# Transformer layer with latent rotary attention and top-1 mixture of experts

A Trainium2 kernel in raw Bass, and a series of changes to it. Each change is traced through the code, then its result is given.

The five engine programs sit in one block and are ordered by semaphores alone. After normalisation, query and key values are split into bf16 parts and stacked in `q_stack` and `k_stack`, with the negated row maxima added as three further rows. Attention runs in eight halves, m = 2 * g + c: the tensor engine writes scores to banks 0 and 1, the scalar engine exponentiates them into `probs`, the weighted sums gather in bank 6 + c, and `acc_sb` takes those sums, `rden` the reciprocal denominators and `attn` the normalised result. The router gives each token one expert, tokens are scattered into `sorted_x`, and 15 tiles of 128 rows pass through expert weights chosen by `tile_exp_i`. Counts that must hold before the first half are seeded by small copies on the scalar engine, memsets on the GPSIMD engine and two matmuls on the tensor engine.

## The inputs

The reference program's inputs, by name, type and shape:

~~~text
L0_attn_hidden_states: float32 [1, 1024, 256]
L0_attn_Wq_down: float32 [64, 256]
L0_attn_bq_down: float32 [64]
L0_attn_Wkv_down: float32 [64, 256]
L0_attn_bkv_down: float32 [64]
L0_attn_Wq_up: float32 [128, 64]
L0_attn_bq_up: float32 [128]
L0_attn_Wk_up: float32 [128, 64]
L0_attn_bk_up: float32 [128]
L0_attn_Wv_up: float32 [256, 64]
L0_attn_bv_up: float32 [256]
L0_attn_Wo: float32 [256, 256]
L0_attn_bo: float32 [256]
L0_ffn_router_w: float32 [8, 256]
L0_ffn_gate_up_proj: float32 [8, 256, 1024]
L0_ffn_down_proj: float32 [8, 512, 256]
L0_ffn_shared_gate_w: float32 [256, 512]
L0_ffn_shared_up_w: float32 [256, 512]
L0_ffn_shared_down_w: float32 [512, 256]
~~~

## The kernel

This version passes the check below. Parts that the changes do not touch are left out, as marked.

~~~python
from contextlib import ExitStack
import numpy as np
import concourse.bass as bass
from concourse import mybir
F32 = mybir.dt.float32
BF16 = mybir.dt.bfloat16
I32 = mybir.dt.int32
ALU = mybir.AluOpType
ACT = mybir.ActivationFunctionType
AX = mybir.AxisListType
P = 128
T, H = 1024, 256
NH, HD, LAT = 16, 16, 64
E, F = 8, 512
EPS = 1e-5
NT = T // P
KH, KF = H // P, F // P
GH = 4
NG = NH // GH
HALF = T // 2
STRIP = P // GH
PARTS_Q = (0, 0, 1, 1, 0, 2)
PARTS_K = (0, 1, 0, 1, 2, 0)
KROWS = len(PARTS_Q) * HD
ROWS = KROWS + 3
TILES = T // P + E - 1
GU = 2 * F
WEXP = KH * GU + KF * H
Q_WORDS = 2 * NH * HALF // 2
K_WORDS = NH * T // 2
STACKS_AT = (E // 2) * WEXP
ARENA = STACKS_AT + Q_WORDS + K_WORDS
def build_kernel(nc, x, lat_w, lat_b, up_w, up_b, v_w, v_b, rope_c, rope_s, router_w, sgu_w, sdn_w,
# ... lines 34 to 36 left out
    with ctx:
        def sb(name, shape, dt=F32):
            return ctx.enter_context(nc.sbuf_tensor(name, shape, dt))
        def sem(name):
            return ctx.enter_context(nc.semaphore(name))
        ps = ctx.enter_context(nc.psum_tensor("ps", [P, 8, 512], F32))
        part_dram = [nc.dram_tensor(f"parts_{s}", [3, 2, P, T], BF16, kind="Internal").ap() for s in "qk"]
        sorted_x = nc.dram_tensor("sorted_x", [TILES * P, H], F32, kind="Internal").ap()
        sorted_y = nc.dram_tensor("sorted_y", [TILES * P, H], F32, kind="Internal").ap()
        arena = sb("arena", [P, ARENA])
        resid = sb("resid", [P, NT, H])
        xn = sb("xn", [P, NT, H])
        v_all = sb("v_all", [P, NG, NT, GH, HD])
        v_group = sb("v_group", [P, NT, GH, STRIP])
        probs = sb("probs", [P, 2, GH, HALF])
        attn = sb("attn", [P, NG, T])
        hid = sb("hid", [P, KF, T])
        acc_sb = sb("acc_sb", [P, 2, HALF])
        rden = sb("rden", [P, 2, HALF])
        cst = sb("cst", [P, 2 * P + 3 * 64 + TILES * E])
        ident_bf = sb("ident_bf", [P, P], BF16)
        before_bf = sb("before_bf", [P, P], BF16)
        ones_bf = sb("ones_bf", [P, P], BF16)
        lat_bias = sb("lat_bias", [P, 1])
        up_bias = sb("up_bias", [P, 4])
        stats = sb("stats", [P, NT, 6])
        mv = sb("mv", [P, NT, 2])
        veps = sb("veps", [P, NT])
        minus_half = sb("minus_half", [P, NT])
        rstd = sb("rstd", [P, NT])
        token_pool = sb("token_pool", [P, 2])
        wait_slot = sb("wait_slot", [P, 1])
        token_act = sb("token_act", [P, 4])
        negmax = sb("negmax", [P, 2, GH * 4])
        split1 = sb("split1", [P, GH * 4])
        split2 = sb("split2", [P, GH * 4])
        negmax_parts = sb("negmax_parts", [P, P], BF16)
        negmax_rows = sb("negmax_rows", [3 * GH * 4, P], BF16)
        tile_exp_i = sb("tile_exp_i", [P, TILES], I32)
        dest_i = sb("dest_i", [P, NT], I32)
        esc = sb("esc", [P, NT])
        esc1 = sb("esc1", [P, NT])
        score = sb("score", [P, NT])
        def words(at, n):
            return arena[:, at:at + n]
        q_stack = words(STACKS_AT, Q_WORDS).bitcast(BF16).rearrange("p (c h t) -> p c h t", c=2, h=NH)
        k_stack = words(STACKS_AT + Q_WORDS, K_WORDS).bitcast(BF16).rearrange("p (h t) -> p h t", h=NH)
        exp_w = words(0, E * WEXP).rearrange("p (e n) -> p e n", e=E)
        at = 0
        def temp(n):
            nonlocal at
            at += n
            return words(at - n, n)
        cos_t, sin_t = temp(T), temp(T)
# ... lines 91 to 111 left out
        tiles_of, start_of, end_of = temp(E), temp(E), temp(E)
        cmpj = temp(TILES * E).rearrange(te, e=E)
        tile_exp = temp(TILES)
        assert at <= STACKS_AT, at
        v_words = v_all[:, :, :, :, :].rearrange("p g t j d -> p (g t j d)")
# ... lines 117 to 136 left out
        earlier = cst[:, c0 + 128:c0 + 192].rearrange("p (e m) -> p e m", e=E)
        tile_no = cst[:, c0 + 192:c0 + 192 + TILES * E].rearrange("p (j e) -> p j e", j=TILES)
        x_in = [sem(f"x_in{i}") for i in range(4)]
        consts_in, latw_in, upw_in, rope_in = sem("consts_in"), sem("latw_in"), sem("upw_in"), sem("rope_in")
        vw_in, router_in, sgu_in, tail_in = sem("vw_in"), sem("router_in"), sem("sgu_in"), sem("tail_in")
        stats_ready, mv_ready, veps_ready = sem("stats_ready"), sem("mv_ready"), sem("veps_ready")
        rstd_ready, half_set = sem("rstd_ready"), sem("half_set")
        xn_ready, xt_psum, xt_ready_a, xt_ready_v = sem("xn_ready"), sem("xt_psum"), sem("xt_ready_a"), sem("xt_ready_v")
        casts_ready, ones_ready = sem("casts_ready"), sem("ones_ready")
        lat_psum, lat_ready = sem("lat_psum"), sem("lat_ready")
        up_psum, up_read, qk_ready = sem("up_psum"), sem("up_read"), sem("qk_ready")
# ... lines 148 to 150 left out
        stacks_in = [sem(f"stacks_in{i}") for i in range(3)]
        v_psum, v_ready = sem("v_psum"), sem("v_ready")
        lgt_psum, lgt_ready, lg_psum, lg_ready = sem("lgt_psum"), sem("lgt_ready"), sem("lg_psum"), sem("lg_ready")
        route_step, onehot_ready, rank_psum, ranks_ready = sem("route_step"), sem("onehot_ready"), sem("rank_psum"), sem("ranks_ready")
        top_ready, esc_ready, score_ready, dest_ready = sem("top_ready"), sem("esc_ready"), sem("score_ready"), sem("dest_ready")
        scaled_ready, zero_set, zeros_in, scattered = sem("scaled_ready"), sem("zero_set"), sem("zeros_in"), sem("scattered")
        bias_added = sem("bias_added")
        gu_psum, gu_read, up_copied, hid_ready = sem("gu_psum"), sem("gu_read"), sem("up_copied"), sem("hid_ready")
        max_scores, max_read = sem("max_scores"), sem("max_read")
        split_step, negmax_split, negmax_turned = sem("split_step"), sem("negmax_split"), sem("negmax_turned")
        negmax_copied, negmax_in = sem("negmax_copied"), sem("negmax_in")
        scores_psum, probs_ready, probs_used = sem("scores_psum"), sem("probs_ready"), sem("probs_used")
# ... lines 163 to 168 left out
        tile_ht_psum, tile_ht_ready, tile_y_psum = sem("tile_ht_psum"), sem("tile_ht_ready"), sem("tile_y_psum")
        tile_y_ready, tile_out = sem("tile_y_ready"), sem("tile_out")
        gathered_in, final_ready, stored = sem("gathered_in"), sem("final_ready"), sem("stored")
        x_dram = x.rearrange("(t p) d -> p t d", p=P)
        out_dram = out.rearrange("(t p) d -> p t d", p=P)
        def q_part(a, g, c):
            rows = slice((g % 2) * GH * HD, (g % 2 + 1) * GH * HD)
            return part_dram[0][a, g // 2, rows, c * HALF:(c + 1) * HALF].rearrange("(h d) t -> d h t", d=HD)
        def k_part(a, g):
            rows = slice((g % 2) * GH * HD, (g % 2 + 1) * GH * HD)
            return part_dram[1][a, g // 2, rows, :].rearrange("(h d) t -> d h t", d=HD)
        block = ctx.enter_context(nc.Block())
        @block.sync
        def _(sp):
# ... lines 183 to 186 left out
            sp.dma_start(lat_bias[:, :], lat_b).then_inc(latw_in, 16)
            sp.dma_start(up_wt, up_w).then_inc(upw_in, 16)
            sp.dma_start(up_bias[:, :], up_b).then_inc(upw_in, 16)
            sp.dma_start(k_stack[KROWS:ROWS, :, :], one_rows).then_inc(upw_in, 16)
            sp.dma_start(router_t, router_w.rearrange("(p k) e -> p k e", k=KH)).then_inc(router_in, 16)
            for i in range(4):
# ... lines 193 to 201 left out
            for n, groups in enumerate(((0,), (1,), (2, 3))):
                for g in groups:
                    hs = slice(GH * g, GH * g + GH)
                    for b in range(len(PARTS_Q)):
                        rows = slice(HD * b, HD * b + HD)
# ... lines 207 to 211 left out
            sp.wait_ge(bias_added, NT)
            sp.wait_ge(dest_ready, 1)
            for e in range(E // 2):
                sp.dma_start(exp_w[:, e, 0:KH * GU], gate_up[e].rearrange("(p k) n -> p (k n)", k=KH)).then_inc(exp_low_in, 16)
                sp.dma_start(exp_w[:, e, KH * GU:], down[e].rearrange("(p k) n -> p (k n)", k=KF)).then_inc(exp_low_in, 16)
            def negmax_load(m, g, c):
                sp.wait_ge(negmax_copied, m + 1)
                for a in range(3):
                    sp.dma_start(q_stack[KROWS + a:KROWS + a + 1, c, bass.ds(GH * g, GH), :].rearrange("p h t -> p (h t)"),
                                 negmax_rows[16 * a:16 * a + 16, :]).then_inc(negmax_in, 16)
            negmax_load(0, 0, 0)
            with sp.Fori(0, NG - 1) as g:
                negmax_load(2 * g + 1, g, 1)
                negmax_load(2 * g + 2, g + 1, 0)
# ... lines 226 to 235 left out
            sp.dma_start(tile_x, sorted_x[0:P, :]).then_inc(tile_in, 16)
            with sp.Fori(1, TILES) as i:
                sp.wait_ge(tile_turned, i)
                sp.dma_start(tile_x, sorted_x[bass.ds(i * P, P), :]).then_inc(tile_in, 16)
# ... lines 240 to 244 left out
        def _(act):
# ... lines 246 to 274 left out
            nc.scalar.activation(esc[:, :], top, ACT.Exp, scale=-1.0).then_inc(esc_ready, 1)
            act.wait_ge(zeros_in, 16)
            for u in range(8):
                b = 0 if u % 2 == 0 else 6
# ... lines 279 to 285 left out
            def negmax_copy(m, c):
                act.wait_ge(negmax_turned, m + 1)
                act.wait_ge(negmax_in, 48 * m)
                nc.scalar.copy(negmax_rows[:, :], ps[0:48, 6 + c, 0:64].bitcast(BF16)).then_inc(negmax_copied, 1)
            act.wait_ge(negmax_turned, 1)
            nc.scalar.copy(negmax_rows[:, :], ps[0:48, 6, 0:64].bitcast(BF16)).then_inc(negmax_copied, 1)
            act.wait_ge(hid_ready, 8)
            for i, token in enumerate((probs_ready, probs_ready, acc_read, acc_read)):
                nc.scalar.copy(token_act[:, i:i + 1], esc[:, 0:1]).then_inc(token, 1)
            def half(g, c, negmax):
                m = 2 * g + c
                for kt in range(NT):
                    step = NT * m + kt
                    for j in range(GH):
                        act.wait_ge(scores_psum, GH * step + j + 1)
                        if j == 0:
                            act.wait_ge(probs_used, step + 1)
                        nc.scalar.activation(probs[:, kt % 2, j, :], ps[:, j % 2, :], ACT.Exp,
                                             scale=HD ** -0.5).then_inc(probs_ready, 1)
                    if kt == 3 and negmax:
                        negmax_copy(m + 1, 1 - c)
                act.wait_ge(probs_used, 2 + NT * (m + 1))
                act.wait_ge(attn_ready, m + 1)
                nc.scalar.copy(acc_sb[:, c, :], ps[:, 6 + c, :]).then_inc(acc_read, 1)
            with act.Fori(0, NG - 1) as g:
                half(g, 0, True)
                half(g, 1, True)
            half(NG - 1, 0, True)
            half(NG - 1, 1, False)
            def evacuate(i):
                act.wait_ge(tile_gu_psum, i + 1)
                nc.scalar.activation(tile_gate, ps[:, 0, :], ACT.Silu).then_inc(tile_gate_ready, 1)
            def down_out(i):
                act.wait_ge(tile_y_psum, i + 1)
                act.wait_ge(tile_out, 16 * i)
                nc.scalar.copy(tile_y, ps[:, 5, 0:H]).then_inc(tile_y_ready, 1)
                act.wait_ge(tile_y_ready, i + 1)
                act.dma_start(sorted_y[bass.ds(i * P, P), :], tile_y).then_inc(tile_out, 16)
            def ht_copy(i):
                act.wait_ge(tile_ht_psum, i + 1)
                nc.scalar.copy(tile_ht, ps[:, 3, :].rearrange("p (k t) -> p k t", k=KF)).then_inc(tile_ht_ready, 1)
            evacuate(0)
            ht_copy(0)
            with act.Fori(1, TILES) as i:
                evacuate(i)
                down_out(i - 1)
                ht_copy(i)
            down_out(TILES - 1)
        @block.vector
        def _(dve):
            nc.vector.memset(negmax_parts[:, :], 0.0).then_inc(casts_ready, 1)
            dve.wait_ge(consts_in, 16)
            nc.vector.tensor_copy(ident_bf[:, :], ident).then_inc(casts_ready, 1)
            nc.vector.tensor_copy(before_bf[:, :], before).then_inc(casts_ready, 1)
            for hf in range(2):
                for t in range(4 * hf, 4 * hf + 4):
                    if t % 2 == 0:
                        dve.wait_ge(x_in[t // 2], 16)
                    nc.vector.bn_stats(stats[:, t, :], resid[:, t, :]).then_inc(stats_ready, 1)
                for t in range(4 * hf, 4 * hf + 4):
                    dve.wait_ge(stats_ready, t + 1)
                    nc.vector.bn_aggr(mv[:, t, :], stats[:, t, :]).then_inc(mv_ready, 1)
                dve.wait_ge(mv_ready, 4 * hf + 4)
                nc.vector.tensor_scalar(veps[:, 4 * hf:4 * hf + 4], mv[:, 4 * hf:4 * hf + 4, 1], EPS, None,
                                        ALU.add).then_inc(veps_ready, 1)
            for hf in range(2):
                dve.wait_ge(rstd_ready, hf + 1)
                for t in range(4 * hf, 4 * hf + 4):
                    nc.vector.tensor_scalar(xn[:, t, :], resid[:, t, :], mv[:, t, 0:1], rstd[:, t:t + 1],
                                            ALU.subtract, ALU.mult).then_inc(xn_ready, 1)
            for hf in range(2):
                dve.wait_ge(xt_psum, 2 * hf + 2)
                nc.vector.tensor_copy(x_t[:, 1, hf * HALF:(hf + 1) * HALF], ps[:, 2 * hf + 1, :]).then_inc(xt_ready_v, 1)
            dve.wait_ge(upw_in, 48)
            dve.wait_ge(rope_in, 32)
            for i in range(4):
                s, c = i % 2, i // 2
                b = 4 * c + 2 * s
                tt = slice(c * HALF, (c + 1) * HALF)
                dve.wait_ge(up_psum, i + 1)
                if i >= 1:
                    dve.wait_ge(high_ready, i)
                nc.vector.tensor_scalar(qk_f[:, 0, :], ps[:, b, :], up_bias[:, 2 * s:2 * s + 1], None, ALU.add)\
                    .then_inc(rot_step, 1)
                nc.vector.scalar_tensor_tensor(rot_a, ps[:, b, :], up_bias[:, 2 * s:2 * s + 1], cos_t[:, tt],
                                               ALU.add, ALU.mult).then_inc(rot_step, 1)
                nc.vector.scalar_tensor_tensor(rot_b, ps[:, b + 1, :], up_bias[:, 2 * s + 1:2 * s + 2], sin_t[:, tt],
                                               ALU.add, ALU.mult).then_inc(up_read, 1)
                dve.wait_ge(rot_step, 2 * i + 2)
                dve.wait_ge(up_read, i + 1)
                nc.vector.tensor_tensor(qk_f[:, 1, :], rot_a, rot_b, ALU.add).then_inc(qk_ready, 1)
                dve.wait_ge(high_ready, i + 1)
                nc.vector.tensor_tensor(res1, qk_f, parts[:, i % 2, 0], ALU.subtract).then_inc(res1_ready, 1)
                dve.wait_ge(mid_ready, i + 1)
                if i >= 1:
                    dve.wait_ge(low_ready, i)
                nc.vector.tensor_tensor(res2, res1, parts[:, i % 2, 1], ALU.subtract).then_inc(res2_ready, 1)
            dve.wait_ge(vw_in, 48)
            for t in range(NT):
                dve.wait_ge(v_psum, 2 * (t // 2) + 2)
                nc.vector.tensor_tensor(v_all[:, :, t, :, :],
                                        ps[:, t // 2, (t % 2) * H:(t % 2) * H + H].rearrange("p (g j d) -> p g j d", g=NG, j=GH),
                                        v_bias.rearrange("p (g j d) -> p g j d", g=NG, j=GH), ALU.add).then_inc(v_ready, 1)
            steps = 0
            def route(ins):
                nonlocal steps
                steps += 1
                ins.then_inc(route_step, 1)
                dve.wait_ge(route_step, steps)
            dve.wait_ge(lg_psum, NT)
            route(nc.vector.tensor_copy(lg, ps[:, 6, 0:NT * E].rearrange("p (t e) -> p t e", t=NT)))
            nc.vector.tensor_reduce(top, lg, AX.X, ALU.max).then_inc(top_ready, 1)
            dve.wait_ge(top_ready, 1)
            route(nc.vector.tensor_tensor(pick, lg, top.unsqueeze(2).to_broadcast([P, NT, E]), ALU.is_equal))
            route(nc.vector.tensor_tensor(pick2, pick, weight_of, ALU.mult))
            route(nc.vector.tensor_reduce(pickmax, pick2, AX.X, ALU.max))
            route(nc.vector.tensor_tensor(onehot, pick2, pickmax.unsqueeze(2).to_broadcast([P, NT, E]), ALU.is_equal))
# ... lines 403 to 416 left out
            route(nc.vector.tensor_tensor(end_of, start_of, tiles_of, ALU.add))
            route(nc.vector.tensor_tensor(cmpj, end_of.unsqueeze(1).to_broadcast([P, TILES, E]), tile_no, ALU.is_le))
            route(nc.vector.tensor_reduce(tile_exp, cmpj, AX.X, ALU.add))
            route(nc.vector.tensor_scalar(tile_exp_i[:, :], tile_exp, float(E - 1), None, ALU.min))
            route(nc.vector.tensor_tensor(pick, passed[:, 0:NT, :], ranks[:, 0, :, :], ALU.add))
            route(nc.vector.scalar_tensor_tensor(pick2, start_of.unsqueeze(1).to_broadcast([P, NT, E]), float(P),
                                                 pick, ALU.mult, ALU.add))
            route(nc.vector.tensor_tensor(pick, pick2, onehot, ALU.mult))
            route(nc.vector.tensor_reduce(dest, pick, AX.X, ALU.add))
            nc.vector.tensor_copy(dest_i[:, :], dest).then_inc(dest_ready, 1)
            def row_max(n, c, i):
                dve.wait_ge(max_scores, n + 1)
                nc.vector.tensor_reduce(negmax[:, c, i:i + 1], ps[:, 2 + 2 * (i % 2):4 + 2 * (i % 2), :], AX.XY,
                                        ALU.max, negate=True).then_inc(max_read, 1)
            def negmax_cut(m, c):
                src = negmax[:, c, :]
                dve.wait_ge(max_read, 16 * (m + 1))
                dve.wait_ge(negmax_turned, m)
                nc.vector.tensor_copy(negmax_parts[:, 0:16], src).then_inc(split_step, 1)
                dve.wait_ge(split_step, 4 * m + 1)
                nc.vector.tensor_tensor(split1[:, :], src, negmax_parts[:, 0:16], ALU.subtract).then_inc(split_step, 1)
                dve.wait_ge(split_step, 4 * m + 2)
                nc.vector.tensor_copy(negmax_parts[:, 16:32], split1[:, :]).then_inc(split_step, 1)
                dve.wait_ge(split_step, 4 * m + 3)
                nc.vector.tensor_tensor(split2[:, :], split1[:, :], negmax_parts[:, 16:32], ALU.subtract).then_inc(split_step, 1)
                dve.wait_ge(split_step, 4 * m + 4)
                nc.vector.tensor_copy(negmax_parts[:, 32:48], split2[:, :]).then_inc(negmax_split, 1)
            for i in range(16):
                row_max(i, 0, i)
            negmax_cut(0, 0)
            for i in range(16):
                row_max(16 + i, 1, i)
            def half(g, c, maxima, negmax_next):
                m = 2 * g + c
                if negmax_next:
                    negmax_cut(m + 1, 1 - c)
                if maxima:
                    for i in range(16):
                        row_max(16 * (m + 2) + i, c, i)
                dve.wait_ge(acc_read, m + 3)
                nc.vector.memset(wait_slot[:, :], 0.0)
                nc.vector.stream_shuffle(rden[:, c, :], acc_sb[:, c, :], [HD] * STRIP).then_inc(den_ready, 1)
                dve.wait_ge(den_ready, m + 1)
                nc.vector.reciprocal(rden[:, c, :], rden[:, c, :]).then_inc(rden_ready, 1)
            with dve.Fori(0, NG - 1) as g:
                half(g, 0, True, True)
                half(g, 1, True, True)
            half(NG - 1, 0, False, True)
            half(NG - 1, 1, False, False)
            for t in range(NT):
                dve.wait_ge(token_psum, t + 1)
                nc.vector.tensor_tensor(resid[:, t, :], ps[:, 6 + t % 2, 0:H], resid[:, t, :], ALU.add).then_inc(token_summed, 1)
            def xt_copy(i):
                dve.wait_ge(tile_turned, i + 1)
                nc.vector.tensor_copy(tile_xt, ps[:, 2, 0:H].rearrange("p (k t) -> p k t", k=KH)).then_inc(tile_xt_ready, 1)
            def gate_up_product(i):
                dve.wait_ge(tile_gate_ready, i + 1)
                nc.vector.tensor_tensor(tile_h, ps[:, 1, :], tile_gate, ALU.mult).then_inc(tile_h_ready, 1)
            xt_copy(0)
            with dve.Fori(0, TILES - 1) as i:
                dve.wait_ge(tile_gu_psum, i + 1)
                xt_copy(i + 1)
                gate_up_product(i)
            gate_up_product(TILES - 1)
            for t in range(NT):
                dve.wait_ge(gathered_in, 16 * NT)
# ... lines 483 to 485 left out
        def _(pool):
            nc.gpsimd.memset(minus_half[:, :], -0.5).then_inc(half_set, 1)
            nc.gpsimd.memset(probs_w[:, 0:H], 0.0).then_inc(zero_set, 1)
            nc.gpsimd.memset(ones_bf[:, :], 1.0).then_inc(ones_ready, 1)
            pool.wait_ge(half_set, 1)
            for hf in range(2):
                pool.wait_ge(veps_ready, hf + 1)
                nc.gpsimd.tensor_tensor(rstd[:, 4 * hf:4 * hf + 4], veps[:, 4 * hf:4 * hf + 4],
                                        minus_half[:, 4 * hf:4 * hf + 4], ALU.pow).then_inc(rstd_ready, 1)
            nc.gpsimd.memset(v_group[:, :, :, :], 1.0).then_inc(ones_ready, 1)
            pool.wait_ge(zero_set, 1)
            pool.dma_start(sorted_x.rearrange("(i p) d -> p i d", p=P),
                           probs_w[:, 0:H].unsqueeze(1).to_broadcast([P, TILES, H])).then_inc(zeros_in, 16)
            pool.wait_ge(vw_in, 48)
            for t in range(NT):
                pool.wait_ge(xn_ready, t + 1)
                nc.gpsimd.tensor_tensor(resid[:, t, :], resid[:, t, :], out_bias, ALU.add).then_inc(bias_added, 1)
            pool.wait_ge(v_ready, NT)
            pool.wait_ge(ones_ready, 2)
            for kt in range(NT):
                nc.gpsimd.tensor_copy(v_group[:, kt, :, 0:HD], v_all[:, 0, kt, :, :]).then_inc(vg_ready, 1)
            pool.wait_ge(score_ready, 1)
            pool.wait_ge(xt_psum, 4)
            for t in range(NT):
                nc.gpsimd.tensor_scalar(xn[:, t, :], xn[:, t, :], score[:, t:t + 1], None, ALU.mult).then_inc(scaled_ready, 1)
            pool.wait_ge(zeros_in, 16)
            for u in range(8):
                fc, c = u % 4, u // 4
                pool.wait_ge(gu_read, 2 * u + 2)
                nc.gpsimd.tensor_tensor(hid[:, fc, c * HALF:(c + 1) * HALF], sh_gate[u % 2], sh_up[u % 2], ALU.mult)\
                    .then_inc(hid_ready, 1)
            pool.wait_ge(dest_ready, 1)
            pool.wait_ge(scaled_ready, NT)
            for t in range(NT):
                pool.indirect_dma_start(out=sorted_x[:, :], out_offset=bass.IndirectOffsetOnAxis(ap=dest_i[:, t:t + 1], axis=0),
                                        in_=xn[:, t, :], in_offset=None).then_inc(scattered, 16)
            for i in range(2):
                nc.gpsimd.memset(token_pool[:, i:i + 1], 0.0).then_inc(attn_ready, 1)
            def half(g, c, refill):
                m = 2 * g + c
                if refill:
                    for kt in range(NT):
                        pool.wait_ge(probs_used, 2 + NT * m + kt + 1)
                        nc.gpsimd.tensor_copy(v_group[:, kt, :, 0:HD], v_all[:, bass.ds(g + 1, 1), kt, :, :].rearrange("p o j d -> p (o j) d"))\
                            .then_inc(vg_ready, 1)
                pool.wait_ge(rden_ready, m + 1)
                nc.gpsimd.tensor_tensor(attn[:, bass.ds(g, 1), c * HALF:(c + 1) * HALF].rearrange("p o t -> p (o t)"),
                                        acc_sb[:, c, :], rden[:, c, :], ALU.mult).then_inc(attn_ready, 1)
            with pool.Fori(0, NG - 1) as g:
                half(g, 0, False)
                half(g, 1, True)
            half(NG - 1, 0, False)
            half(NG - 1, 1, False)
            pool.wait_ge(tile_out, 16 * TILES)
            pool.wait_ge(token_psum, NT)
            for t in range(NT):
                pool.indirect_dma_start(out=gathered[:, t, :], out_offset=None, in_=sorted_y[:, :],
                                        in_offset=bass.IndirectOffsetOnAxis(ap=dest_i[:, t:t + 1], axis=0)).then_inc(gathered_in, 16)
        @block.tensor
        def _(pe):
# ... lines 546 to 553 left out
            for c in range(2):
# ... lines 555 to 559 left out
                last.then_inc(lat_psum, 1)
            pe.wait_ge(upw_in, 48)
            for i in range(4):
                s, c = i % 2, i // 2
# ... lines 564 to 568 left out
                last.then_inc(up_psum, 1)
            pe.wait_ge(vw_in, 48)
            pe.wait_ge(up_read, 2)
            for t in range(NT):
                pe.matmul(ps[:, t // 2, (t % 2) * H:(t % 2) * H + H], lat[64:P, t * P:(t + 1) * P], v_wt[64:P, :],
                          start=True, stop=True).then_inc(v_psum, 1)
            pe.wait_ge(router_in, 16)
            pe.wait_ge(up_read, 4)
            for c in range(2):
                for k in range(KH):
                    last = pe.matmul(ps[0:E, 4 + c, :], router_t[:, k, :], x_t[:, k, c * HALF:(c + 1) * HALF],
                                     start=(k == 0), stop=(k == KH - 1))
                last.then_inc(lgt_psum, 1)
            pe.wait_ge(lgt_ready, 2)
            for t in range(NT):
                pe.transpose(ps[:, 6, t * E:(t + 1) * E], logit_t[0:E, t * P:(t + 1) * P], ident[0:E, 0:E]).then_inc(lg_psum, 1)
            pe.wait_ge(onehot_ready, 1)
            pe.wait_ge(casts_ready, 3)
            pe.wait_ge(ones_ready, 2)
            pe.matmul(ps[:, 7, 0:NT * E], before_bf[:, :], onehot_bf, start=True, stop=True)
            pe.matmul(ps[:, 7, NT * E:2 * NT * E], ones_bf[:, :], onehot_bf, start=True, stop=True).then_inc(rank_psum, 1)
            def max_tile(n, g, c, i):
                j, qt = i // 4, i % 4
                pe.wait_ge(max_read, n - 1)
                for kh in range(2):
                    last = pe.matmul(ps[:, 2 + 2 * (i % 2) + kh, :],
                                     q_stack[0:KROWS, c, bass.ds(GH * g + j, 1), qt * P:(qt + 1) * P].rearrange("p o t -> p (o t)"),
                                     k_stack[0:KROWS, bass.ds(GH * g + j, 1), kh * HALF:(kh + 1) * HALF].rearrange("p o t -> p (o t)"),
                                     start=True, stop=True)
                last.then_inc(max_scores, 1)
            def negmax_turn(m, c):
                pe.wait_ge(negmax_split, m + 1)
                pe.transpose(ps[:, 6 + c, 0:64].bitcast(BF16), negmax_parts[:, :], ident_bf[:, :]).then_inc(negmax_turned, 1)
            pe.wait_ge(ranks_ready, 1)
            pe.wait_ge(v_ready, NT)
            pe.wait_ge(lgt_ready, 2)
            pe.wait_ge(stacks_in[0], 16 * 18)
            pe.wait_ge(sgu_in, 16)
            for u in range(8):
                fc, c = u % 4, u // 4
                b = 0 if u % 2 == 0 else 6
                if u >= 2:
                    pe.wait_ge(gu_read, 2 * (u - 1))
                for w in range(2):
                    for k in range(KH):
                        last = pe.matmul(ps[:, b + w, :], sgu[:, k, w * F + fc:(w + 1) * F:KF],
                                         x_t[:, k, c * HALF:(c + 1) * HALF], start=(k == 0), stop=(k == KH - 1))
                        if u == 7 and k == 0:
                            last.then_inc(probs_used, 1)
                last.then_inc(gu_psum, 1)
# ... lines 619 to 630 left out
            def half(g, c, maxima, negmax_next):
                m = 2 * g + c
                def score_tile(kt, j):
                    n = GH * (NT * m + kt) + j
                    pe.wait_ge(probs_ready, n + 1)
                    pe.matmul(ps[:, j % 2, :],
                              k_stack[0:ROWS, bass.ds(GH * g + j, 1), kt * P:(kt + 1) * P].rearrange("p o t -> p (o t)"),
                              q_stack[0:ROWS, c, bass.ds(GH * g + j, 1), :].rearrange("p o t -> p (o t)"),
                              start=True, stop=True).then_inc(scores_psum, 1)
                def weigh(kt):
                    step = NT * m + kt
                    pe.wait_ge(probs_ready, GH * step + GH + 2)
                    if c == 0:
                        pe.wait_ge(vg_ready, NT * g + kt + 1)
                    for j in range(GH):
                        last = pe.matmul(ps[STRIP * j:STRIP * j + STRIP, 6 + c, :], v_group[:, kt, j, :], probs[:, kt % 2, j, :],
                                         start=(kt == 0), stop=(kt == NT - 1))
                    last.then_inc(probs_used, 1)
# ... lines 649 to 665 left out
                weigh(NT - 1)
            with pe.Fori(0, NG - 1) as g:
                half(g, 0, True, True)
                half(g, 1, True, True)
# ... lines 670 to 684 left out
            def turn_tile(i):
                pe.wait_ge(tile_in, 16 * (i + 1))
                for k in range(KH):
                    last = pe.transpose(ps[:, 2, k * P:(k + 1) * P], tile_x[:, k::KH], ident)
                last.then_inc(tile_turned, 1)
            def expert_of(i):
                return pe.value_load(tile_exp_i[0:1, bass.ds(i, 1)], min_val=0, max_val=E - 1)
            def weights(e, at_, n):
                return exp_w[:, bass.ds(e, 1), at_:at_ + n].rearrange("p o n -> p (o n)")
            def gate_up_tile(i, e):
                pe.wait_ge(tile_xt_ready, i + 1)
                for w in range(2):
                    for k in range(KH):
                        last = pe.matmul(ps[:, w, :], tile_xt[:, k, :], weights(e, k * GU + w * F, F),
                                         start=(k == 0), stop=(k == KH - 1))
                last.then_inc(tile_gu_psum, 1)
            def turn_h(i):
                pe.wait_ge(tile_h_ready, i + 1)
                for k in range(KF):
                    last = pe.transpose(ps[:, 3, k * P:(k + 1) * P], tile_h[:, k::KF], ident)
                last.then_inc(tile_ht_psum, 1)
            def down_tile(i, e):
                pe.wait_ge(tile_ht_ready, i + 1)
                for k in range(KF):
                    last = pe.matmul(ps[:, 5, 0:H], tile_ht[:, k, :], weights(e, KH * GU + k * H, H),
                                     start=(k == 0), stop=(k == KF - 1))
                last.then_inc(tile_y_psum, 1)
# ... lines 712 to 716 left out
            turn_h(0)
            with pe.Fori(1, TILES - 1) as i:
                gate_up_tile(i, expert_of(i))
                turn_tile(i + 1)
                down_tile(i - 1, expert_of(i - 1))
                turn_h(i)
            gate_up_tile(TILES - 1, expert_of(TILES - 1))
            pe.wait_ge(tile_y_ready, TILES - 2)
            down_tile(TILES - 2, expert_of(TILES - 2))
            turn_h(TILES - 1)
            pe.wait_ge(tile_y_ready, TILES - 1)
            down_tile(TILES - 1, expert_of(TILES - 1))
def _constants():
    ident = np.eye(P, dtype=np.float32)
    before = np.triu(np.ones((P, P), np.float32), 1)
    weight_of = np.tile(np.arange(E, 0, -1, dtype=np.float32), NT)
    steps_128 = np.tile(P * np.arange(E, dtype=np.float32), E)
    earlier = np.tril(np.ones((E, E), np.float32), -1).reshape(-1)
    tile_no = np.repeat(np.arange(TILES, dtype=np.float32), E)
    row = np.concatenate([weight_of, steps_128, earlier, tile_no])
    return np.concatenate([ident, before, np.tile(row, (P, 1))], 1)
def _rope():
    dim = H // 4
    inv = (np.float32(1) / np.float32(10000.0) ** (np.arange(0, dim, 2, dtype=np.float32) / np.float32(dim))).astype(np.float32)
    freq = np.outer(np.arange(T, dtype=np.float32), inv).astype(np.float32).T
    cos, sin = np.cos(freq).astype(np.float32), np.sin(freq).astype(np.float32)
    return np.concatenate([cos] * 4), np.concatenate([-sin, -sin, sin, sin])
def kernel(**inputs):
    import concourse.bacc as bacc
    from concourse.bass_utils import run_bass_kernel_spmd
    a = {k.split("_", 1)[1]: np.asarray(v) for k, v in inputs.items()}
    swap = np.r_[64:128, 0:64]
    wq, wk = a["attn_Wq_up"].T, a["attn_Wk_up"].T
    bq, bk = a["attn_bq_up"], a["attn_bk_up"]
    wo = a["attn_Wo"].T.reshape(NG, GH, HD, H)
    wo_pad = np.zeros((GH, STRIP, NG, H), np.float32)
    wo_pad[:, :HD] = wo.transpose(1, 2, 0, 3)
    v_w = np.zeros((P, H), np.float32)
# ... lines 755 to 778 left out
    for name, value in arrays.items():
        arrays[name] = np.ascontiguousarray(value)
        args.append(nc.dram_tensor(name, arrays[name].shape, mybir.dt.from_np(arrays[name].dtype), kind="ExternalInput").ap())
    out = nc.dram_tensor("out", [T, H], F32, kind="ExternalOutput").ap()
# ... lines 783 to 786 left out
~~~

## The check

Each version is built for the chip and then run in the instruction-level simulator with its race detector on. The run must end, and the outputs must be finite and agree with the reference within bounds. A version can fail by a data race (a PSUM bank conflict among them), a semaphore race, a deadlock, NaN or inf, wrong values, a read of memory that it has not written, or a refusal by the build. The simulator fills memory that was never written with NaN and refuses most reads of bytes that still belong to an earlier tile.

## Change 1, to the kernel above

~~~diff
--- before.py
+++ after.py
@@ -65,12 +65,11 @@
         minus_half = sb("minus_half", [P, NT])
         rstd = sb("rstd", [P, NT])
         token_pool = sb("token_pool", [P, 2])
-        wait_slot = sb("wait_slot", [P, 1])
         token_act = sb("token_act", [P, 4])
         negmax = sb("negmax", [P, 2, GH * 4])
         split1 = sb("split1", [P, GH * 4])
         split2 = sb("split2", [P, GH * 4])
-        negmax_parts = sb("negmax_parts", [P, P], BF16)
+        negmax_parts = sb("negmax_parts", [P, 3 * GH * 4], BF16)
         negmax_rows = sb("negmax_rows", [3 * GH * 4, P], BF16)
         tile_exp_i = sb("tile_exp_i", [P, TILES], I32)
         dest_i = sb("dest_i", [P, NT], I32)
@@ -333,7 +332,6 @@
             down_out(TILES - 1)
         @block.vector
         def _(dve):
-            nc.vector.memset(negmax_parts[:, :], 0.0).then_inc(casts_ready, 1)
             dve.wait_ge(consts_in, 16)
             nc.vector.tensor_copy(ident_bf[:, :], ident).then_inc(casts_ready, 1)
             nc.vector.tensor_copy(before_bf[:, :], before).then_inc(casts_ready, 1)
@@ -453,8 +451,8 @@
                 if maxima:
                     for i in range(16):
                         row_max(16 * (m + 2) + i, c, i)
+                dve.wait_ge(dest_ready, 1)
                 dve.wait_ge(acc_read, m + 3)
-                nc.vector.memset(wait_slot[:, :], 0.0)
                 nc.vector.stream_shuffle(rden[:, c, :], acc_sb[:, c, :], [HD] * STRIP).then_inc(den_ready, 1)
                 dve.wait_ge(den_ready, m + 1)
                 nc.vector.reciprocal(rden[:, c, :], rden[:, c, :]).then_inc(rden_ready, 1)
@@ -583,7 +581,7 @@
             for t in range(NT):
                 pe.transpose(ps[:, 6, t * E:(t + 1) * E], logit_t[0:E, t * P:(t + 1) * P], ident[0:E, 0:E]).then_inc(lg_psum, 1)
             pe.wait_ge(onehot_ready, 1)
-            pe.wait_ge(casts_ready, 3)
+            pe.wait_ge(casts_ready, 2)
             pe.wait_ge(ones_ready, 2)
             pe.matmul(ps[:, 7, 0:NT * E], before_bf[:, :], onehot_bf, start=True, stop=True)
             pe.matmul(ps[:, 7, NT * E:2 * NT * E], ones_bf[:, :], onehot_bf, start=True, stop=True).then_inc(rank_psum, 1)
@@ -598,7 +596,8 @@
                 last.then_inc(max_scores, 1)
             def negmax_turn(m, c):
                 pe.wait_ge(negmax_split, m + 1)
-                pe.transpose(ps[:, 6 + c, 0:64].bitcast(BF16), negmax_parts[:, :], ident_bf[:, :]).then_inc(negmax_turned, 1)
+                pe.wait_ge(casts_ready, 2)
+                pe.transpose(ps[0:48, 6 + c, 0:64].bitcast(BF16), negmax_parts[:, :], ident_bf[:, :]).then_inc(negmax_turned, 1)
             pe.wait_ge(ranks_ready, 1)
             pe.wait_ge(v_ready, NT)
             pe.wait_ge(lgt_ready, 2)
~~~

The change narrows `negmax_parts` to 48 columns, drops its memset and the `wait_slot` memset, transposes into `ps[0:48, ...]`, adds waits on `dest_ready` and `casts_ready`, and lowers a `casts_ready` count. Two things are to be checked: whether the 48 transposed partitions cover all that `negmax_copy` reads, and whether `stream_shuffle` reads `acc_sb` only after `acc_read` reaches `m + 3`.

`negmax_cut` writes `negmax_parts[:, 0:16]`, then columns 16:32, then 32:48, with a `split_step` wait before every later step, and the last copy raises `negmax_split`. The buffer now has 3 * 4 * 4 = 48 columns, so all of it is written once `pe.wait_ge(negmax_split, m + 1)` passes, without any memset. Turned, 48 columns fill partitions 0 to 47, and `negmax_copy` reads `ps[0:48, 6 + c, 0:64].bitcast(BF16)`, the same region. `casts_ready` is raised by the copies into `ident_bf` and `before_bf`, two increments against both waits of 2, so the identity is in place too.

`acc_read` receives two increments from the `token_act` copies and one per half from the copy into `acc_sb`. A count of m + 3 therefore includes the copy of half m, and that wait stands directly before `stream_shuffle`. The added wait needs `dest_ready` at 1, which the vector engine's own copy into `dest_i` raises ahead of every half. The removed memset wrote `wait_slot` and raised no semaphore, so no wait rested on it.

Verdict: it passes the check.

Result: the version passed the check.

## Change 2, on top of change 1

~~~diff
--- before.py
+++ after.py
@@ -354,7 +354,7 @@
             for hf in range(2):
                 dve.wait_ge(xt_psum, 2 * hf + 2)
                 nc.vector.tensor_copy(x_t[:, 1, hf * HALF:(hf + 1) * HALF], ps[:, 2 * hf + 1, :]).then_inc(xt_ready_v, 1)
-            dve.wait_ge(upw_in, 48)
+            dve.wait_ge(upw_in, 32)
             dve.wait_ge(rope_in, 32)
             for i in range(4):
                 s, c = i % 2, i // 2
@@ -380,7 +380,7 @@
                 nc.vector.tensor_tensor(res2, res1, parts[:, i % 2, 1], ALU.subtract).then_inc(res2_ready, 1)
             dve.wait_ge(vw_in, 48)
             for t in range(NT):
-                dve.wait_ge(v_psum, 2 * (t // 2) + 2)
+                dve.wait_ge(v_psum, t + 1)
                 nc.vector.tensor_tensor(v_all[:, :, t, :, :],
                                         ps[:, t // 2, (t % 2) * H:(t % 2) * H + H].rearrange("p (g j d) -> p g j d", g=NG, j=GH),
                                         v_bias.rearrange("p (g j d) -> p g j d", g=NG, j=GH), ALU.add).then_inc(v_ready, 1)
@@ -451,7 +451,6 @@
                 if maxima:
                     for i in range(16):
                         row_max(16 * (m + 2) + i, c, i)
-                dve.wait_ge(dest_ready, 1)
                 dve.wait_ge(acc_read, m + 3)
                 nc.vector.stream_shuffle(rden[:, c, :], acc_sb[:, c, :], [HD] * STRIP).then_inc(den_ready, 1)
                 dve.wait_ge(den_ready, m + 1)
@@ -595,8 +594,8 @@
                                      start=True, stop=True)
                 last.then_inc(max_scores, 1)
             def negmax_turn(m, c):
+                pe.wait_ge(casts_ready, 2)
                 pe.wait_ge(negmax_split, m + 1)
-                pe.wait_ge(casts_ready, 2)
                 pe.transpose(ps[0:48, 6 + c, 0:64].bitcast(BF16), negmax_parts[:, :], ident_bf[:, :]).then_inc(negmax_turned, 1)
             pe.wait_ge(ranks_ready, 1)
             pe.wait_ge(v_ready, NT)
~~~

The change lowers the vector engine's `upw_in` wait to 32, makes its `v_psum` wait `t + 1`, drops its `dest_ready` wait in `half`, and swaps two waits in `negmax_turn`. Two things are to be checked: whether `upw_in` at 32 guarantees that `up_bias` has landed, and whether each `v_all` add reads its `ps` bank free of a concurrent matmul write.

Three DMAs from the sync engine raise `upw_in` by 16 each: `up_wt`, `up_bias` and the rows `k_stack[KROWS:ROWS, :, :]`, 48 in all. The Trainium skill's page "DMA: Bandwidth & Descriptors" states that completion is not FIFO per issuing engine. A count of 32 can come from `up_wt` with `up_bias`, or from `up_wt` with the `k_stack` rows while `up_bias` is in flight. `dve.wait_ge(upw_in, 32)` thus names no definite pair of transfers, which is a semaphore race. A chip would not be harmed by this wait alone: the tensor engine waits for 48 before the matmuls that raise `up_psum`, and the vector engine awaits `up_psum` before it reads `up_bias`.

The matmuls for t = 0 and t = 1 both write bank 0, columns 0:256 and 256:512. With `dve.wait_ge(v_psum, t + 1)` the add for t = 0 may read that bank while the matmul for t = 1 writes it, a second fault and a real bank collision. The vector engine's program reaches the `upw_in` wait before the `v_all` loop, so the semaphore race is met first.

Verdict: it fails with a semaphore race.

Result: the version failed with a semaphore race.

~~~text
SemaphoreRace: DVE (I-1660) waits for semaphore $106 upw_in >= 32, which can be met by SP (I-57) (incremented it to 16), SP (I-58) (incremented it to 32) and also by SP (I-58) (incremented it to 32), SP (I-59) (incremented it to 48): on hardware the wait may pass after either.
~~~

## Change 3, to the kernel above

~~~diff
--- before.py
+++ after.py
@@ -317,7 +317,8 @@
                 nc.scalar.activation(tile_gate, ps[:, 0, :], ACT.Silu).then_inc(tile_gate_ready, 1)
             def down_out(i):
                 act.wait_ge(tile_y_psum, i + 1)
-                act.wait_ge(tile_out, 16 * i)
+                if not isinstance(i, int) or i > 0:
+                    act.wait_ge(tile_out, 16 * i)
                 nc.scalar.copy(tile_y, ps[:, 5, 0:H]).then_inc(tile_y_ready, 1)
                 act.wait_ge(tile_y_ready, i + 1)
                 act.dma_start(sorted_y[bass.ds(i * P, P), :], tile_y).then_inc(tile_out, 16)
@@ -326,7 +327,10 @@
                 nc.scalar.copy(tile_ht, ps[:, 3, :].rearrange("p (k t) -> p k t", k=KF)).then_inc(tile_ht_ready, 1)
             evacuate(0)
             ht_copy(0)
-            with act.Fori(1, TILES) as i:
+            evacuate(1)
+            down_out(0)
+            ht_copy(1)
+            with act.Fori(2, TILES) as i:
                 evacuate(i)
                 down_out(i - 1)
                 ht_copy(i)
@@ -431,7 +435,8 @@
             def negmax_cut(m, c):
                 src = negmax[:, c, :]
                 dve.wait_ge(max_read, 16 * (m + 1))
-                dve.wait_ge(negmax_turned, m)
+                if not isinstance(m, int) or m > 0:
+                    dve.wait_ge(negmax_turned, m)
                 nc.vector.tensor_copy(negmax_parts[:, 0:16], src).then_inc(split_step, 1)
                 dve.wait_ge(split_step, 4 * m + 1)
                 nc.vector.tensor_tensor(split1[:, :], src, negmax_parts[:, 0:16], ALU.subtract).then_inc(split_step, 1)
~~~

The change peels the scalar engine's iteration for tile 1 out of its `Fori` loop and omits the `tile_out` and `negmax_turned` waits where the Python index is the integer 0. Two things are to be checked: whether `evacuate`, `down_out` and `ht_copy` still run once per tile in the original order, and whether every omitted wait was for a count of zero.

The scalar program used to be `evacuate(0)`, `ht_copy(0)`, then for i = 1 to 14 `evacuate(i)`, `down_out(i - 1)`, `ht_copy(i)`, and last `down_out(TILES - 1)`. Now the calls for i = 1 are written out, and `act.Fori(2, TILES)` runs i = 2 to 14. `evacuate` and `ht_copy` get tiles 0, 1 and 2 to 14; `down_out` gets 0, then 1 to 13, then 14. That is 15 calls each in the old sequence, so every count on `tile_y_ready` and `tile_out` is reached as before the peel.

`down_out(0)` carries the integer 0, and its omitted wait was for `tile_out` at 16 * 0 = 0. In the loop i - 1 starts at 1 and the wait stays at 16 or more; `down_out(TILES - 1)` has the integer 14 and waits for 224. For `negmax_cut` the call `negmax_cut(0, 0)` drops a wait for `negmax_turned` at 0. The other calls pass m + 1, from 1 up to 7, and keep theirs. A count starts at 0, so a wait for 0 never held anything back.

Verdict: it passes the check.

Result: the version passed the check.

## Change 4, on top of change 1

~~~diff
--- before.py
+++ after.py
@@ -380,7 +380,7 @@
                 nc.vector.tensor_tensor(res2, res1, parts[:, i % 2, 1], ALU.subtract).then_inc(res2_ready, 1)
             dve.wait_ge(vw_in, 48)
             for t in range(NT):
-                dve.wait_ge(v_psum, 2 * (t // 2) + 2)
+                dve.wait_ge(v_psum, t + 1)
                 nc.vector.tensor_tensor(v_all[:, :, t, :, :],
                                         ps[:, t // 2, (t % 2) * H:(t % 2) * H + H].rearrange("p (g j d) -> p g j d", g=NG, j=GH),
                                         v_bias.rearrange("p (g j d) -> p g j d", g=NG, j=GH), ALU.add).then_inc(v_ready, 1)
@@ -595,8 +595,8 @@
                                      start=True, stop=True)
                 last.then_inc(max_scores, 1)
             def negmax_turn(m, c):
+                pe.wait_ge(casts_ready, 2)
                 pe.wait_ge(negmax_split, m + 1)
-                pe.wait_ge(casts_ready, 2)
                 pe.transpose(ps[0:48, 6 + c, 0:64].bitcast(BF16), negmax_parts[:, :], ident_bf[:, :]).then_inc(negmax_turned, 1)
             pe.wait_ge(ranks_ready, 1)
             pe.wait_ge(v_ready, NT)
~~~

The change makes the vector engine wait for `v_psum` at `t + 1` instead of at an even count per pair of tiles, and swaps the two waits at the head of `negmax_turn`. Two things are to be checked: whether `negmax_turn` transposes only after `ident_bf` and `negmax_parts` are written, and whether each `v_all` add reads its `ps` bank free of a concurrent matmul write.

`negmax_turn` still places `pe.wait_ge(casts_ready, 2)` and `pe.wait_ge(negmax_split, m + 1)` before its transpose, in the other order. The copies into `ident_bf` and `before_bf` give the two casts, and the third copy into `negmax_parts` raises `negmax_split`. Both operands are written before the transpose, so this place holds.

The tensor engine writes tile t to `ps[:, t // 2, (t % 2) * H:(t % 2) * H + H]` with H = 256. Tiles 0 and 1 are the two halves of bank 0, both on all 128 partitions, and the loop issues them with no wait between them. Each raises `v_psum` by 1. The old counts were 2, 2, 4, 4 and so on, which let a bank be read only after both its matmuls. The new counts are 1, 2, 3, 4.

At t = 0 the add passes at `v_psum` 1 and reads columns 0:256, while the matmul for t = 1 may be writing columns 256:512 of the same bank. The Trainium skill's page "PSUM — Partial Sum Buffer" says that two engines on one bank and quadrant collide even at disjoint columns, and the hardware does not arbitrate. Tiles 2, 4 and 6 repeat it.

Verdict: it fails with a data race.

Result: the version failed with a data race.

~~~text
PsumBankConflict: PSUM bank conflict (core 0): DVE READ(ps) and the earlier PE WRITE(ps) both use PSUM bank 0, partitions 0-31, and nothing orders them: the earlier instruction is PE instruction #30 and engine DVE is only synchronized with PE instructions through #29. Two engines may not access one 2048-byte PSUM bank within the same 32-partition quadrant at the same time, reads included and whether or not their bytes overlap (here partitions 0-127 on PE and 0-127 on DVE): the bank is one single-ported RAM per partition and the hardware does not arbitrate. On trn2 the NEFF runs to completion and NRT reports TRAINIUM_NC_ERROR_TYPE_PSUM_COLLISION (NRT_EXEC_COMPLETED_WITH_ERR, code 1004), a colliding read can return corrupted data and a colliding Activation or DVE write is mostly dropped; measured for every pairing of a PE write, an Activation read or write and a DVE read or write in one block, clean across quadrants and across banks. Order the two with a semaphore wait, or put them on different banks. (neuron-cc's scheduler fences such pairs, in a pass concourse does not run; Tile serializes the accesses to each PSUM bank.)
[cut]
~~~
